# A change to a kernel

A Trainium2 kernel in raw Bass. Each change is traced through the code before it is run; then its result is given, and at the end why.

## The inputs

From the reference program:

~~~python
kernel_name = 'mk_gnn_preln_d2_gnn_r8_27dfb2'
~~~

The reference program's inputs, by name, type and shape:

~~~text
x: float32 [6250, 512]
src: int32 [100000]
dst: int32 [100000]
L0_gnn_W_src: float32 [512, 512]
L0_gnn_b_src: float32 [512]
L0_gnn_W_dst: float32 [512, 512]
L0_gnn_b_dst: float32 [512]
L0_gnn_W_val: float32 [512, 512]
L0_gnn_b_val: float32 [512]
L0_gnn_attn_l: float32 [8, 64]
L0_gnn_attn_r: float32 [8, 64]
L1_gnn_W1: float32 [512, 512]
L1_gnn_b1: float32 [512]
L1_gnn_W2: float32 [512, 512]
L1_gnn_b2: float32 [512]
~~~

## The kernel

This version passes the check below. Parts that the changes do not touch are left out, as marked.

~~~python
import numpy as np
import concourse.bass as bass
from concourse import mybir
from contextlib import ExitStack
F32 = mybir.dt.float32
BF16 = mybir.dt.bfloat16
F16 = mybir.dt.float16
I32 = mybir.dt.int32
ALU = mybir.AluOpType
ACT = mybir.ActivationFunctionType
AX = mybir.AxisListType
ds = bass.ds
P = 128
N, E, D, H = 6250, 100000, 512, 8
F = D // H
KC = D // P
TILES = -(-N // P)
NP = TILES * P
LAST = N - (TILES - 1) * P
J = -(-E // P)
EP = J * P
SLOTS = 8
BANKS = 4
AW = D + H
class Cut:
    def __init__(self, chunks):
        self.chunks = chunks
        self.edges = chunks * P
        self.groups = EP // self.edges
        self.slots = SLOTS // chunks
        unroll = 2 * self.slots
        self.steps = -(-(self.groups + TILES - 1) // unroll) * unroll
        self.blocks = -(-self.steps // P)
CUT = Cut(2)
CHUNK_BLOCKS = -(-J // P)
UNITS = J // 2
RING = (6, 8)
SIXTH = -(-2 ** 16 // 6)
GE = CUT.edges
GROUPS = CUT.groups
SP = CUT.steps
XL = 8
OS = 8
EARLY_X1 = 20
LATE_X1 = 16
IDX = 24
PER_IDX = IDX // 2
GPAD = -(-J // IDX) * IDX
LAG = 2
OFFS = 8
MSGS = 3
PAIRS = 3
WB = 12
ROW = 391
ROWS = EP // ROW
SEEK = 7
HALF = 24
XACT = 3
AHEAD = 8
GCOLS = 250
PCOLS = J - GCOLS
PB = -(-PCOLS // P)
Q = 4
ZW = 184
KT = 4
NA = -(-TILES // KT)
EARLY = 16
V1 = 9
V_AT = (V1 + 18, V1 + 25)
EXP_AT = (V1 + 31, V1 + 32)
W_AT = (V1 + 36, V1 + 37, V1 + 37, V1 + 38, V1 + 39, V1 + 39, TILES, TILES)
HT = 4
ER_LOAD = 104
RDEN = 8
XR = 4
SHORT = 3
BIG = 1e38
EPS = 1e-5
SLOPE = 0.2
class Step:
    def __init__(self, k, j, count, inner, turn=None):
        self.k, self.j, self.count, self.inner, self.turn = k, j, count, inner, turn
    def live(self, lag=0):
        return self.inner or 0 <= self.k - lag < self.count
    def past(self, n, lag=0):
        return self.inner or self.k - lag >= n
def pipelined(eng, count, unroll, lag, body, tail=0):
    lo = -(-(lag + unroll) // unroll) * unroll
    hi = lo + (count - tail - lo) // unroll * unroll
    for k in range(lo):
        body(Step(k, k % unroll, count, False, k // unroll))
    if hi > lo:
        with eng.Fori(0, (hi - lo) // unroll) as i:
            for j in range(unroll):
                body(Step(i * unroll + (lo + j), j, count, True, i + lo // unroll))
    for k in range(max(lo, hi), count + lag):
        body(Step(k, k % unroll, count, False, k // unroll))
def build(nc, x, src, dst, W_src, b_src, W_dst, b_dst, W_val, b_val, attn_l, attn_r, W1, b1, W2, b2, out):
    ctx = ExitStack()
    with ctx:
        def sb(name, shape, dt=F32):
            return ctx.enter_context(nc.sbuf_tensor(name, shape, dt))
        def ps(name, shape):
            return ctx.enter_context(nc.psum_tensor(name, shape, F32))
        def sem(name):
            return ctx.enter_context(nc.semaphore(name))
        def dram(name, shape, dt=F32):
            return nc.dram_tensor(name, shape, dt, kind="Internal").ap()
# ... lines 109 to 154 left out
        need_i = sb("need_i", [P, CUT.blocks], I32)
        slotcol_i = [sb(f"slotcol_i_{name}", [P, CUT.blocks], I32) for name in ("gat", "gcn")]
        ends_row = sb("ends_row", [1, UNITS + 1], I32)
# ... lines 158 to 202 left out
        def late_slot(k):
            return 2 * ((UNITS - RING[1] + k % LATE_X1 // 2) % RING[1]) + k % 2
        def x1_early(t):
            return early_x1[:, t, :] if t < 8 else rows[:, t - 8, :] if t < 16 else wmat[:, t - 16, 0:D]
        class Region:
            def __init__(self, ap):
                self.ap, self.at = ap, 0
            def __call__(self, n):
                self.at += n
                assert self.at <= self.ap.shape[1]
                return self.ap[:, self.at - n:self.at]
# ... lines 214 to 253 left out
        def low_blocks():
            whole, rest = divmod(PCOLS, P)
            blocks = [((misc, hist_ps)[lo // BANKS], lo, min(BANKS, whole - lo), P) for lo in range(0, whole, BANKS)]
            return blocks + [(sum_ps[0], whole, 1, rest)] * (rest > 0)
        def ht_out(slot):
            return rows[:, (4, 5, 0, 1)[slot], :]
        def acc(t):
            return big[:, ds(t * AW, D)]
        def first(t):
            return big[:, ds(t * D, D)]
# ... lines 264 to 270 left out
        ends_kept, tabs_kept, tabs_in, chunks_in = map(sem, ("ends_kept", "tabs_kept", "tabs_in", "chunks_in"))
# ... lines 272 to 329 left out
        def slot_total(t, par, per=16):
            return (t - par) * (per // 2) + per
        def all_landed(eng, pair, count):
            for b in range(2):
                n = sum(1 for k in range(count) if k // AHEAD % 2 == b)
                if n:
                    eng.wait_ge(pair[b], 16 * n)
        def all_kept(eng, pair, per=16):
            eng.wait_ge(pair[0], per * ((TILES + 1) // 2))
            eng.wait_ge(pair[1], per * (TILES // 2))
        def all_placed(eng):
            eng.wait_ge(w_placed, 2 * CUT.blocks)
            eng.wait_ge(w_placed_odd, 2 * CUT.blocks)
        waits_passed = {eng: sem(f"waits_passed_{eng}") for eng in ("pool", "dve")}
        def wait_alone(name, eng, which, value):
            eng.wait_ge(which, value)
            eng.sem_inc(waits_passed[name], 1)
        def on_all(vec):
            return vec.rearrange("(a n) -> a n", a=1).broadcast_to([P, D])
# ... lines 349 to 352 left out
        def _(dve):
            def did(ins):
                prep[0] += 1
                ins.then_inc(dve_prep, 1)
                dve.wait_ge(dve_prep, prep[0])
            def issue(ins):
                prep[0] += 1
                ins.then_inc(dve_prep, 1)
            def settle():
                dve.wait_ge(dve_prep, prep[0])
            def turned():
                pe_steps[0] += 1
                dve.wait_ge(pe_prep, pe_steps[0])
# ... lines 366 to 374 left out
            def statistics(chunks):
                for c in chunks:
                    dve.wait_ge(x_in[c], 16)
                    with dve.Fori(0, 2) as i:
                        for n in range(XL // 2):
                            t = i * (XL // 2) + (c * XL + n)
                            dve.bn_stats(stat[:, t, :], first(t)).then_inc(stat_set, 1)
# ... lines 382 to 414 left out
            def find_rows(g):
                at = slice(g * SEEK, (g + 1) * SEEK)
                if rows_counted[0]:
                    dve.wait_ge(counted, rows_counted[0])
                for t in range(at.start, at.stop):
                    issue(dve.tensor_scalar(below[:, t % SEEK, 0:ROWS - 1], hist_ps[:, 0:ROWS - 1], node[:, t:t + 1], None,
                                            ALU.is_lt, ALU.add, accum_out=row_of[:, t:t + 1]))
                settle()
                did(dve.tensor_copy(er_idx[:, at], row_of[:, at]))
                marks[f"rows{g}"] = prep[0]
            def count_in_rows(g):
                dve.wait_ge(seek_in[g % 2], 16 * SEEK * (g // 2 + 1))
                if rows_counted[0]:
                    dve.wait_ge(counted, rows_counted[0])
                rows_counted[0] += SEEK
                for t in range(g * SEEK, (g + 1) * SEEK):
                    dve.tensor_scalar(below[:, t % SEEK, 0:ROW], seek_ring[:, t % (2 * SEEK), :], node[:, t:t + 1], None,
                                      ALU.is_lt, ALU.add, accum_out=in_row[:, t:t + 1]).then_inc(counted, 1)
            def group_rows():
                dve.wait_ge(firsts_in, 32)
                (first_i, last_i), row = g_i, g_row
                counted, summed = first_i.bitcast(F32), last_i.bitcast(F32)
                did(dve.memset(row[:, 0, :], 1e6))
                did(dve.memset(row[:, 1, :], 0.0))
                did(dve.tensor_scalar(first_i, first_i, 7, None, ALU.arith_shift_right))
                did(dve.tensor_scalar(last_i, last_i, 7, None, ALU.arith_shift_right))
                did(dve.tensor_copy(row[:, 1, 0:GROUPS], first_i))
                did(dve.tensor_copy(row[:, 0, 0:GROUPS], last_i))
                did(dve.scalar_tensor_tensor(counted, row[:, 0, 0:GROUPS], 1.0, row[:, 1, 0:GROUPS], ALU.add, ALU.subtract))
                did(dve.tensor_tensor_scan(summed, ones[0:1, 0:1].to_broadcast([1, GROUPS]), counted, 0.0, ALU.mult, ALU.add))
                did(dve.tensor_tensor(row[:, 0, 0:GROUPS], summed, counted, ALU.subtract))
                did(dve.tensor_copy(first_i, summed))
                marks["ends_of_units"] = prep[0]
                did(dve.tensor_tensor(summed, row[:, 1, 0:GROUPS], row[:, 0, 0:GROUPS], ALU.subtract))
                did(dve.tensor_copy(row[:, 1, 0:1], summed[:, 0:1]))
                did(dve.tensor_tensor(row[:, 1, 1:GROUPS], summed[:, 1:GROUPS], summed[:, 0:GROUPS - 1], ALU.subtract))
            turned()
            for g in range(4):
                find_rows(g)
            statistics(range(HALF // XL, TILES // XL))
            dve.wait_ge(x_in[TILES // XL], 16)
            dve.bn_stats(stat[:, TILES - 1, :], first(TILES - 1)).then_inc(stat_set, 1)
            dve.wait_ge(stat_set, TILES)
            moments(1, slice(HALF, TILES))
            for g in range(2):
                count_in_rows(g)
            for g in range(4, TILES // SEEK):
# ... lines 462 to 467 left out
            for bank, lo in zip(mm, range(0, TILES, D // (2 * H))):
                n = min(D // (2 * H), TILES - lo)
                dve.tensor_tensor(eler[:, lo:lo + n, :], bank[:, 0:n * 2 * H].rearrange("p (t q) -> p t q", q=2 * H),
                                  blr[:, :].unsqueeze(1).to_broadcast([P, n, 2 * H]), ALU.add).then_inc(eler_set, 1)
# ... lines 472 to 475 left out
            def split(at, to):
                as_is = lambda ap: ap[:, 0:whole * KT, :].rearrange("p (a k) h -> p a k h", k=KT)
                parts = el_parts[:, at, :, :, :]
                return ((parts[:, :, :, 0:whole].rearrange("p k h a -> p a k h"), as_is(to)),
                        (parts[:, 0, :, whole], to[:, whole * KT, :]))
# ... lines 481 to 491 left out
            dve.wait_ge(counted, TILES)
            did(dve.scalar_tensor_tensor(small[:, 1, :], row_of, float(ROW), in_row, ALU.mult, ALU.add))
            marks["pos"] = prep[0]
            dve.wait_ge(edges_in, 16)
# ... lines 496 to 501 left out
            did(dve.tensor_tensor(hist[:, :], small[:, 2, :], small[:, 1, :], ALU.subtract))
            did(dve.tensor_scalar(hist[:, :], hist[:, :], 0.0, None, ALU.max))
            marks["hist"] = prep[0]
            did(dve.tensor_copy(small[:, 0, :], node_i[:, :]))
# ... lines 506 to 514 left out
            turned()
            for bank, lo, n, rows_in in low_blocks():
                issue(dve.tensor_copy(low_T[0:rows_in, lo:lo + n, :], bank[0:rows_in, 0:n * P].rearrange("p (b n) -> p b n", n=P)))
            settle()
            marks["low_T"] = prep[0]
            dve.wait_ge(step_of_set, 1)
            blocks = CUT.blocks
            turned()
            did(dve.memset(g_val, 1.0))
            did(dve.tensor_copy(g_first, tr[0][:, 0:blocks]))
            did(dve.tensor_copy(g_val[:, :, 1], tr[0][:, blocks:2 * blocks]))
            for g in range(blocks):
                issue(dve.tensor_scalar(g_from[:, g, :], step_of, g_first[:, g:g + 1], None, ALU.is_ge))
            settle()
            marks["from"] = prep[0]
            turned()
            cols = stepcols[:, :, :]
            did(dve.tensor_copy(cols[:, 0:2, :], tr[1][:, 0:2 * blocks].rearrange("p (b v) -> p v b", v=2)))
            did(dve.tensor_scalar(gidx[:, :], cols[:, 0, :], -1.0, None, ALU.add))
            marks["gidx"] = prep[0]
            did(dve.tensor_copy(need_i[:, :], cols[:, 0, :]))
            did(dve.tensor_scalar(slotcol_i[0][:, :], gidx[:, :], float(SIXTH), None, ALU.mult))
            did(dve.tensor_scalar(slotcol_i[0][:, :], slotcol_i[0][:, :], 16, None, ALU.arith_shift_right))
            did(dve.tensor_copy(cols[:, 4, :], slotcol_i[0][:, :]))
            did(dve.scalar_tensor_tensor(cols[:, 5, :], cols[:, 4, :], -float(RING[0]), cols[:, 0, :], ALU.mult, ALU.add))
            did(dve.tensor_scalar(slotcol_i[0][:, :], cols[:, 5, :], -1.0, float(2 * AW), ALU.add, ALU.mult))
            did(dve.tensor_scalar(slotcol_i[1][:, :], gidx[:, :], RING[1] - 1, None, ALU.bitwise_and))
            did(dve.tensor_scalar(slotcol_i[1][:, :], slotcol_i[1][:, :], float(2 * D), None, ALU.mult))
            did(dve.tensor_tensor(cols[:, 4, :], cols[:, 1, :], stepf[:, 0:blocks], ALU.add))
            did(dve.tensor_scalar(tile0[:, :], cols[:, 4, :], float(P), None, ALU.mult))
            did(dve.tensor_scalar(cols[:, 5, :], cols[:, 4, :], float(TILES - 1), float(AW), ALU.min, ALU.mult))
            marks["slots"] = prep[0]
            turned()
            did(dve.memset(slot_i[0:1, 0:LAG], 0))
            did(dve.tensor_copy(slot_i[0:1, LAG:LAG + blocks * P], mm[0][0:1, 0:blocks * P]))
            marks["slots_out"] = prep[0]
# ... lines 551 to 620 left out
            def scores(at):
                did(dve.tensor_tensor(el[:, at, :], el[:, at, :], top[:, at, :], ALU.add))
                did(dve.scalar_tensor_tensor(el[:, at, :], el[:, at, :], SLOPE, el[:, at, :], ALU.mult, ALU.max))
# ... lines 624 to 646 left out
            for i, (side, b) in enumerate(turns):
# ... lines 648 to 650 left out
                if side == "dst":
                    got = tr[i % 2][:, :].rearrange("p (b c w) -> p b w c", b=2, c=2)
                    for k in range(2):
                        n_w = min(P, SP - (b + k) * P)
                        at = slice((b + k) * P * 2, ((b + k) * P + n_w) * 2)
                        issue(dve.tensor_copy(ndrel[:, at].rearrange("p (w c) -> p w c", c=2), got[:, k, 0:n_w, :]))
                else:
                    n = min(D, J - b * P)
                    issue(dve.tensor_copy(src_group[:, b * P:b * P + n], tr[i % 2][:, 0:n]))
            settle()
# ... lines 661 to 663 left out
            def top_local(h):
                issue(dve.tensor_tensor_scan(top[:, late, h], pen[:, late], el[:, late, h], top[:, PCOLS - 1, h:h + 1],
                                             ALU.add, ALU.max))
            carries(top_local, False)
            marks["top"] = prep[0]
            def back_local(h):
                issue(dve.tensor_tensor_scan(top[:, ::-1, h], pen[:, 1:J + 1][:, ::-1], top[:, ::-1, h], -BIG,
                                             ALU.add, ALU.max))
            carries(back_local, True)
            for half, at in enumerate(halves):
# ... lines 674 to 679 left out
            for b in range(CUT.blocks):
                n_w = min(P, SP - b * P)
                for q in range(4):
                    i = 4 * b + q
# ... lines 684 to 686 left out
                                        tr[0][:, :].rearrange("p (q w) -> p w q", q=4)[:, 0:n_w, :]).then_inc(w_placed, 1)
            all_placed(dve)
            dve.wait_ge(v_sum, TILES)
            did(dve.memset(big[:, scanned:ringed], 0.0))
            def load_offs(k):
                return nc.values_load_multi_w_load_instructions(
                    slot_i[0:1, ds(k, OFFS)], engines=(mybir.EngineType.DVE,), min_val=0,
                    max_val=(TILES - 1) * AW, skip_runtime_bounds_check_because="clamped when the table is made")[1]
            def aggregate_weighted(a):
                offs, need, slot = [None], [None], [None]
                def step(s):
                    if s.j % OFFS == 0:
                        if s.live():
                            _, need[0] = nc.values_load_multi_w_load_instructions(
                                need_row[:, ds(s.turn * WB + s.j // 2, OFFS // 2)],
                                engines=(mybir.EngineType.DVE,), min_val=1, max_val=UNITS)
                            _, slot[0] = nc.values_load_multi_w_load_instructions(
                                slot_row[0][:, ds(s.k, OFFS)], engines=(mybir.EngineType.DVE,), min_val=0,
                                max_val=(RING[0] - 1) * 2 * AW, skip_runtime_bounds_check_because="masked when the table is made")
                        offs[0] = load_offs(s.k)
                    if s.live():
                        weights = w_ps[s.j // WB][:, s.j % WB, :].rearrange("p (c h) -> p c h", c=2)
                        if s.j % WB == 0:
                            dve.wait_ge(w_ps_set, s.turn * 2 + (s.j // WB + 1))
                        if s.j % 2 == 0:
                            dve.wait_ge(a["rows_ready"], need[0][s.j % OFFS // 2])
                        got = rows_wmat[:, ds(slot[0][s.j % OFFS], 2 * AW)].rearrange("p (c n) -> p c n", c=2)
                        dve.tensor_tensor(msgs[:, s.j % MSGS, :, 0:D].rearrange("p c (h f) -> p c h f", f=F),
                                          got[:, :, 0:D].rearrange("p c (h f) -> p c h f", f=F),
                                          weights.unsqueeze(3).to_broadcast([P, 2, H, F]), ALU.mult).then_inc(msg_set, 1)
                    if s.live(LAG):
                        w, bank = s.k - LAG, (s.j - LAG) % PAIRS
                        dve.wait_ge(a["step_sum"], w + 1)
                        if s.past(1, LAG):
                            dve.wait_ge(a["acc_added"], 2 * w)
                        o = offs[0][s.j % OFFS]
                        for half, bank_ps in enumerate((sum_ps[bank], half_ps[bank])):
                            part = big[:, ds(o + half * (AW // 2), AW // 2)]
                            dve.tensor_tensor(part, part, bank_ps[:, 0:AW // 2], ALU.add).then_inc(a["acc_added"], 1)
                pipelined(dve, SP, 2 * WB, LAG, step)
            def aggregate(a):
                offs = [None]
                def step(s):
                    if s.j % OFFS == 0:
                        offs[0] = load_offs(s.k)
                    if s.live(LAG):
                        w, bank = s.k - LAG, (s.j - LAG) % BANKS
                        dve.wait_ge(a["step_sum"], w + 1)
                        if s.past(1, LAG):
                            dve.wait_ge(a["acc_added"], w)
                        o = offs[0][s.j % OFFS]
                        dve.tensor_tensor(big[:, ds(o, D)], big[:, ds(o, D)], sum_ps[bank][:, :], ALU.add).then_inc(a["acc_added"], 1)
                pipelined(dve, SP, OFFS, LAG, step)
            dve.wait_ge(tabs_in, 64)
            dve.wait_ge(big_zeroed, 1)
            aggregate_weighted(agg[0])
            def bank_out(m, s, lag):
                if s.live(lag):
                    t, par = s.k - lag, (s.j - lag) % 2
                    dve.wait_ge(m["turned"], t + 1)
                    if s.past(2, lag):
                        dve.wait_ge(m["summed"], t - 1)
                    dve.tensor_copy(rows[:, 4 + par, :], tr[par][:, :]).then_inc(m["hT_set"], 1)
            dve.wait_ge(bval_in, 16)
            dve.wait_ge(agg[0]["acc_added"], 2 * SP)
            den = big[:, :].rearrange("p (t n) -> p t n", n=AW)[:, :, D:AW]
            def invert(lo, hi, before):
                dve.tensor_scalar(rden[:, lo:hi, :], den[:, lo:hi, :], 1e-16, None, ALU.max).then_inc(rden_set, 1)
                dve.wait_ge(rden_set, before + 1)
                dve.reciprocal(rden[:, lo:hi, :], rden[:, lo:hi, :]).then_inc(rden_set, 1)
                dve.wait_ge(rden_set, before + 2)
            invert(0, RDEN, 0)
            def begin_tile(s):
                t = s.k
                a_t = acc(t).rearrange("p (h f) -> p h f", f=F)
                dve.tensor_tensor(a_t, a_t, rden[:, t, :].unsqueeze(2).to_broadcast([P, H, F]),
                                  ALU.mult).then_inc(xr_scaled, 1)
                dve.wait_ge(xr_in[s.j], (t - s.j) * (16 // XR) + (16 + xr_before[s.j]))
                dve.scalar_tensor_tensor(xr_ring[:, s.j, :], bias[:, :], ind[:, ds(t, 1)], xr_ring[:, s.j, :],
                                         ALU.mult, ALU.add).then_inc(xb_set, 1)
            def tile_moments(t, par):
                wait_alone("dve", dve, x1_set, t + 1)
                dve.bn_stats(x1_stats[:, par, :], acc(t)).then_inc(x1_stat, 1)
                wait_alone("dve", dve, x1_stat, t + 1)
                dve.bn_aggr(mv[:, par, :], x1_stats[:, par, :]).then_inc(x1_var, 1)
            def tile_scale(t, par, reused):
                dve.wait_ge(x1_std, t + 1)
                if reused:
                    dve.wait_ge(mids[0]["h_set"], t - 1)
                dve.reciprocal(rstd[:, par:par + 1], std[:, par:par + 1]).then_inc(x1_rstd, 1)
                dve.wait_ge(x1_rstd, t + 1)
                dve.tensor_scalar(nmr[:, par:par + 1], mv[:, par, 0:1], rstd[:, par:par + 1], -1.0,
                                  ALU.mult, ALU.mult).then_inc(x1_nmr, 1)
# ... lines 780 to 800 left out
            def between(s):
                if s.live():
                    t = s.k
                    dve.scalar_tensor_tensor(acc(t), acc(t), dinv[:, ds(t, 1)], bias[:, :],
                                             ALU.mult, ALU.add).then_inc(mids[1]["y_set"], 1)
                bank_out(mids[1], s, 2)
                if s.live(4):
                    t = s.k - 4
                    dve.wait_ge(mids[1]["seeded"], t + 1)
                    dve.scalar_tensor_tensor(acc(t), b2_row, small[:, 6, ds(t, 1)], acc(t),
                                             ALU.mult, ALU.add).then_inc(b_added, 1)
# ... lines 812 to 815 left out
            def finish(t, x1):
                dve.wait_ge(relu_set, t + 1)
                dve.tensor_tensor(acc(t), acc(t), x1, ALU.add).then_inc(out_set, 1)
# ... lines 819 to 822 left out
            for k in range(TILES - EARLY_X1):
                if k >= LATE_X1 and k % 2 == 0:
                    n = 1 + (k - LATE_X1) // 2
                    dve.wait_ge(x1_in[n], 16 * min(2, TILES - EARLY_X1 - k) + x1_before[n])
                finish(k + EARLY_X1, gcn_ring[:, late_slot(k), :])
        def load_x(eng, c):
            eng.dma_start(big[:, c * XL * D:(c + 1) * XL * D].rearrange("p (t d) -> p t d", d=D),
                          x[c * XL * P:(c + 1) * XL * P, :].rearrange("(t p) d -> p t d", p=P)).then_inc(x_in[c], 16)
        @block.sync
        def _(sp):
# ... lines 833 to 843 left out
            def load_firsts(s):
                with nc.allow_non_contiguous_dma(reason="first and last dst of every group"):
                    sp.dma_start(g_i[s], dst_rows[:, s * (GE - 1):s * (GE - 1) + 1].rearrange(
                        "g e -> e g")).then_inc(firsts_in, 16)
# ... lines 848 to 862 left out
            for t in range(TILES):
# ... lines 864 to 875 left out
                if t == 36:
                    with nc.allow_non_contiguous_dma(reason="single dst at the borders of partitions"):
                        sp.dma_start(edgecols_i[1:P, 0:1], dst_flat[0:P - 1, J - 1:J]).then_inc(borders_in, 16)
                        sp.dma_start(edgecols_i[0:P - 1, 1:2], dst_flat[1:P, 0:1]).then_inc(borders_in, 16)
# ... lines 880 to 895 left out
            by_block = low_tab.rearrange("(b r) n -> r b n", r=P)
            for bank, lo, n, rows_in in low_blocks():
                sp.dma_start(by_block[0:rows_in, lo:lo + n, :], low_T[0:rows_in, lo:lo + n, :]).then_inc(low_kept, 16)
            sp.wait_ge(low_kept, 16 * len(low_blocks()))
            def load_tabs():
                sp.wait_ge(ends_kept, 16)
                sp.wait_ge(tabs_kept, 48)
                sp.dma_start(ends_row[:, 0:UNITS], ends_tab).then_inc(tabs_in, 16)
                for n in range(2):
                    sp.dma_start(slot_row[n], slot_tab[n].rearrange("b p -> (b p)")[0:SP].rearrange(
                        "(a n) -> a n", a=1)).then_inc(tabs_in, 16)
                with nc.allow_non_contiguous_dma(reason="the count of every second step"):
                    sp.dma_start(need_row, need_tab.rearrange("b p -> (b p)")[0:SP].rearrange(
                        "(a n two) -> a n two", a=1, two=2)[:, :, 1]).then_inc(tabs_in, 16)
            def load_idx(at, b):
                sp.dma_start(row_idx[:, b, :], src_group[:, ds(at, IDX)]).then_inc(idx_in[b], 16)
            def load_x1(k):
                done = x1_in[0] if k < LATE_X1 else x1_in[1 + (k - LATE_X1) // 2]
                t = k + EARLY_X1
                sp.dma_start(gcn_ring[:, late_slot(k), :], x1_tab[t * P:(t + 1) * P, :]).then_inc(done, 16)
            def relay(a, done, refill=False):
                units, freed, free = a["units"], a["freed"], [None]
                def step(s):
                    g, u = s.k, s.j % units
                    sp.wait_ge(a["rows_in"][u], s.turn * (2 * PER_IDX // units * 32) + (s.j // units * 32 + 32 + a["rows_before"][u]))
                    sp.sem_inc(a["rows_ready"], 1)
                    if s.j % PER_IDX == 0 and (s.inner or g + PER_IDX < UNITS):
                        load_idx((s.turn * 2 + (s.j // PER_IDX + 1)) * IDX, (s.j // PER_IDX + 1) % 2)
                    if s.j % 4 == 0:
                        lo = freed if not s.inner and g == 0 else 0
                        n = 4 if s.inner else min(4, UNITS - g)
                        _, ends = nc.values_load_multi_w_load_instructions(
                            ends_row[:, ds(g + lo - freed, n - lo)], engines=(mybir.EngineType.SP,), min_val=1,
                            max_val=SP)
                        free[0] = (None,) * lo + tuple(ends)
                    if s.past(freed):
                        sp.wait_ge(done, free[0][s.j % 4])
                        sp.sem_inc(a["slot_free"], 1)
                        if refill and not s.inner and g - freed >= UNITS - units:
                            for c in range(2):
                                load_x1(2 * (g - freed - (UNITS - units)) + c)
                pipelined(sp, UNITS, 2 * PER_IDX, 0, step)
                if refill:
                    sp.wait_ge(done, SP)
                    for k in range(LATE_X1 - 2 * freed, LATE_X1):
                        load_x1(k)
            def load_low(s):
                if s.past(4):
                    sp.wait_ge(src_hot_set, (s.k - 3) * (KT - 1))
                    sp.wait_ge(far_dist, s.k - 3)
                if not s.inner and s.k == ER_LOAD:
                    all_landed(sp, er_scattered, TILES)
                    sp.dma_start(er.rearrange("p j h -> p (j h)"),
                                 er_tab[0:EP, :].rearrange("(p j) h -> p (j h)", j=J)).then_inc(er_in, 16)
                sp.dma_start(low_all[:, s.j, :], low_tab[ds(s.k * Q, Q), :].rearrange("q n -> (q n)").rearrange(
                    "(a n) -> a n", a=1).broadcast_to([P, Q * P])).then_inc(low_in[s.j], 16)
            pipelined(sp, PCOLS // Q, 4, 0, load_low, tail=PCOLS // Q - ER_LOAD)
            with nc.allow_non_contiguous_dma(reason="one step of the tables per partition"):
                sp.dma_start(need_tab.rearrange("b p -> p b"), need_i[:, :]).then_inc(tabs_kept, 16)
                for n in range(2):
                    sp.dma_start(slot_tab[n].rearrange("b p -> p b"), slotcol_i[n][:, :]).then_inc(tabs_kept, 16)
            sp.wait_ge(dve_prep, marks["tables"])
            load_idx(0, 0)
            all_landed(sp, el_in, GCOLS)
            load_tabs()
            by_part = w_tab.rearrange("g n -> (g n)").rearrange("(p n) -> p n", p=P)
            for half, at in enumerate(halves):
                at = slice(at.start * H, at.stop * H)
                sp.wait_ge(w_exp, half + 1)
                sp.dma_start(by_part[:, at], edge[:, at]).then_inc(w_kept, 16)
            relay(agg[0], msg_set)
            load_idx(0, 0)
            sp.wait_ge(msg_set, SP)
            sp.wait_ge(agg[0]["onehot_set"], SP)
            def load_xr(t, slot):
                sp.dma_start(xr_ring[:, slot, :], x[ds(t * P, P), :]).then_inc(xr_in[slot], 16)
            for t in range(2):
                load_xr(t, t)
            sp.dma_start(wmat[:, :, 0:D], W1.rearrange("(k p) n -> p k n", p=P)).then_inc(mids[0]["w_in"], 16)
            for t in range(2, XR):
                load_xr(t, t)
            def keep_table(m, tab, s, lag):
                if s.live(lag):
                    t, par = s.k - lag, (s.j - lag) % 2
                    sp.wait_ge(m["tab_set"], t + 1)
                    sp.dma_start(tab[ds(t * P, P), :], rows[:, 6 + par, :]).then_inc(m["kept"][par], 16)
            def residual(s):
                if s.live(2):
                    t = s.k - 2
                    sp.wait_ge(x1_set, t + 1)
                    sp.dma_start(x1_tab[ds(t * P, P), :], acc(t)).then_inc(x1_kept[s.j % 2], 16)
                    ahead = t + XR
                    if s.inner or ahead < TILES - 1:
                        load_xr(ahead, (s.j + 2) % XR)
                    elif ahead == TILES - 1:
                        sp.dma_start(xr_ring[0:LAST, ahead % XR, :], x[ahead * P:N, :]).then_inc(xr_in[ahead % XR], 16)
                keep_table(mids[0], h2_tab, s, 5)
# ... lines 993 to 996 left out
            sp.dma_start(b2_row, on_all(b2)).then_inc(b_in[1], 16)
            sp.wait_ge(mids[0]["summed"], TILES)
            sp.dma_start(wmat[:, :, 0:D], W2.rearrange("(k p) n -> p k n", p=P)).then_inc(mids[1]["w_in"], 16)
            all_kept(sp, x1_kept)
            relay(agg[1], agg[1]["step_sum"])
            load_idx(0, 0)
            for t in range(8):
                sp.dma_start(x1_early(t), x1_tab[t * P:(t + 1) * P, :]).then_inc(x1_early_in, 16)
            def between(s):
                keep_table(mids[1], h3_tab, s, 0)
# ... lines 1007 to 1012 left out
            for t in range(TILES):
                sp.wait_ge(out_set, t + 1)
                n = min(P, N - t * P)
                sp.dma_start(out[t * P:t * P + n, :], acc(t)[0:n, :]).then_inc(out_kept, 16)
                if EARLY_X1 <= t < TILES - LATE_X1:
# ... lines 1018 to 1020 left out
        def _(pool):
# ... lines 1022 to 1052 left out
            def collect_dst():
                pool.wait_ge(dve_prep, marks["gidx"])
                for b in range(CUT.blocks):
                    pool.indirect_dma_start(dst_i_of[:, b, :], None, dst_rows,
                                            bass.IndirectOffsetOnAxis(ap=gidx[:, b:b + 1], axis=0)).then_inc(stepdst_in, 16)
            pool.wait_ge(el_kept, 16)
            pool.wait_ge(edges_in, 16)
            def collect(lo, hi):
                for n in range(lo, hi):
                    if n % AHEAD == 0 and n >= 2 * AHEAD:
                        pool.wait_ge(el_in[n // AHEAD % 2], n // (2 * AHEAD) * (16 * AHEAD))
                    at = PCOLS + n
                    pool.indirect_dma_start(el[:, at, :], None, el_tab, bass.IndirectOffsetOnAxis(
                        ap=src_flat[:, at:at + 1], axis=0)).then_inc(el_in[n // AHEAD % 2], 16)
# ... lines 1067 to 1088 left out
            def gather(tab, a, ring):
                def step(s):
                    g, u, b = s.k, s.j % a["units"], s.j // PER_IDX
                    if s.past(a["units"]):
                        wait_alone("pool", pool, a["slot_free"], g - a["units"] + 1)
                    if s.j % PER_IDX == 0:
                        wait_alone("pool", pool, idx_in[b], s.turn * 16 + (16 + a["idx_before"][b]))
                    for i in range(2):
                        n = s.j % PER_IDX * 2 + i
                        pool.indirect_dma_start(
                            ring[:, 2 * u + i, :], None, tab,
                            bass.IndirectOffsetOnAxis(ap=row_idx[:, b, n:n + 1], axis=0)).then_inc(a["rows_in"][u], 16)
                pipelined(pool, UNITS, 2 * PER_IDX, 0, step)
            pool.wait_ge(dve_prep, marks["tables"])
            all_kept(pool, v_kept)
            gather(v_tab, agg[0], gat_ring)
            def residual(s):
                if s.live():
                    t = s.k
                    wait_alone("pool", pool, xr_scaled, t + 1)
                    wait_alone("pool", pool, xb_set, t + 1)
                    pool.tensor_tensor(acc(t), acc(t), xr_ring[:, s.j, :], ALU.add).then_inc(x1_set, 1)
# ... lines 1111 to 1117 left out
        def _(act):
# ... lines 1119 to 1122 left out
            def load_ht(t, slot):
                act.dma_start(ht_ring[:, slot, :], ht_tab[ds(t, 1), :, :].rearrange("a p n -> p (a n)")).then_inc(ht_in[slot], 16)
            def deviations(n, at):
                act.wait_ge(ln_set, 9 * n + 7)
                act.activation(ln[:, 3, at], ln[:, 1, at], ACT.Sqrt, bias=epsc[:, 0:1]).then_inc(std_set, 1)
                act.wait_ge(ln_set, 9 * n + 9)
# ... lines 1129 to 1157 left out
            def value(s):
                t, par = s.k, s.j % 2
                act.wait_ge(v_sum, t + 1)
                if s.past(2):
                    act.wait_ge(v_kept[par], slot_total(t - 2, par))
                act.activation(rows[:, par, :], sm[par][:, :], ACT.Copy).then_inc(v_set, 1)
                if s.inner or t + HT < TILES:
                    load_ht(t + HT, s.j)
                act.wait_ge(v_set, t + 1)
                act.dma_start(v_tab[ds(t * P, P), :], rows[:, par, :]).then_inc(v_kept[par], 16)
# ... lines 1168 to 1170 left out
            def far(s):
                g, par = s.k, s.j % 2
                act.wait_ge(low_in[s.j], (g - s.j) * 4 + (16 + low_before[s.j]))
                act.activation(src_far[:, par, :], low_all[:, s.j, :], ACT.Abs, bias=far_id[:, 0:1]).then_inc(far_dist, 1)
                act.wait_ge(far_dist, g + 1)
                if s.past(2):
                    act.wait_ge(el_summed, g - 1)
                act.activation(src_hot[:, par, KT - 1, :], src_far[:, par, :], ACT.Relu,
                               bias=ones[:, 0:1], scale=-1.0).then_inc(far_set, 1)
            pipelined(act, PCOLS // Q, 4, 0, far)
            def exponentials(half):
                at = halves[half]
                act.wait_ge(dve_prep, marks[f"arg{half}"])
                act.activation(el[:, at, :], el[:, at, :], ACT.Exp).then_inc(w_exp, 1)
            def place_odd(n):
                b, lo = divmod(n, 2)
                n_w, q = min(P, SP - b * P), 2 * lo + 1
                if n == 0:
                    act.wait_ge(dve_prep, marks["tables"])
                    act.wait_ge(w_kept, 32)
                act.wait_ge(w_turned, 4 * b + q + 1)
                act.activation(w_step[:, b * P:b * P + n_w, 4 * q:4 * q + 4],
                               tr[1][:, :].rearrange("p (q w) -> p w q", q=4)[:, 0:n_w, :], ACT.Copy).then_inc(w_placed_odd, 1)
# ... lines 1194 to 1202 left out
            def weights_out(n, b):
                at = ds(n * WB, WB) if isinstance(n, int) and n * WB + WB <= SP or not isinstance(n, int) else slice(n * WB, SP)
                n_w = WB if not isinstance(n, int) else min(WB, SP - n * WB)
                act.activation(w_ps[b][:, 0:n_w, :], w_step[:, at, :], ACT.Copy).then_inc(w_ps_set, 1)
            def make_onehots(a):
                def step(s):
                    n = s.k
                    if s.past(1):
                        act.wait_ge(a["onehot_set"], n)
                    for c in range(2):
                        act.activation(dist[:, c, :], iota[:, :], ACT.Abs,
                                       bias=ndrel[:, ds(n * 2 + c, 1)]).then_inc(a["dist_set"], 1)
                    act.wait_ge(a["dist_set"], 2 * n + 2)
                    if s.past(2):
                        act.wait_ge(a["step_sum"], n - 1)
                    if a["weighted"]:
                        act.activation(msgs[:, s.j % MSGS, :, D:AW], w_step[:, ds(n, 1), :].rearrange("p w (c h) -> p (w c) h", c=2),
                                       ACT.Copy)
                    act.activation(onehot[:, s.j % 2, :, :], dist[:, :, :], ACT.Relu,
                                   bias=ones[:, 0:1], scale=-1.0).then_inc(a["onehot_set"], 1)
                    if a["weighted"] and s.j % WB == 2:
                        half = s.j // WB
                        batch = s.turn * 2 + (half + 1)
                        if s.inner or batch * WB < SP:
                            weights_out(batch, (half + 1) % 2)
# ... lines 1228 to 1234 left out
            def table_out(m, s, lag):
                if s.live(lag):
                    t, par = s.k - lag, (s.j - lag) % 2
                    act.wait_ge(m["summed"], t + 1)
                    if s.past(2, lag):
                        act.wait_ge(m["kept"][par], slot_total(t - 2, par))
                    act.activation(rows[:, 6 + par, :], mm[par][:, :], ACT.Copy).then_inc(m["tab_set"], 1)
                    if m is mids[0]:
                        act.wait_ge(x1_kept[par], slot_total(t, par))
                    act.activation(acc(t), mm[par][:, :], ACT.Copy, scale=2.0).then_inc(m["seeded"], 1)
            def normalized(t, par, reused):
                act.wait_ge(x1_nmr, t + 1)
                if reused:
                    act.wait_ge(mids[0]["turned"], t - 1)
                act.activation(rows[:, 2 + par, :], acc(t), ACT.Relu,
                               bias=nmr[:, par:par + 1], scale=rstd[:, par:par + 1]).then_inc(mids[0]["h_set"], 1)
            def residual(s):
                first_tiles = not s.inner and s.k < SHORT + 2
                if s.live(1):
                    t, par = s.k - 1, (s.j - 1) % 2
                    act.wait_ge(x1_var, t + 1)
                    act.activation(std[:, par:par + 1], mv[:, par, 1:2], ACT.Sqrt,
                                   bias=eps_deg[:, ds(t, 1)], scale=deg[:, ds(t, 1)]).then_inc(x1_std, 1)
                if first_tiles and 1 <= s.k <= SHORT:
                    normalized(s.k - 1, (s.k - 1) % 2, s.k >= 3)
                if s.live(2) and not (first_tiles and s.k - 2 < SHORT):
                    normalized(s.k - 2, s.j % 2, s.past(2, 2))
                table_out(mids[0], s, 4)
            pipelined(act, TILES, 2, 4, residual)
            make_onehots(agg[1])
            def between(s):
                if s.live(1):
                    t, par = s.k - 1, (s.j - 1) % 2
                    act.wait_ge(mids[1]["y_set"], t + 1)
                    if s.past(2, 1):
                        act.wait_ge(mids[1]["turned"], t - 1)
                    act.activation(rows[:, 2 + par, :], acc(t), ACT.Relu,
                                   scale=dinv[:, ds(t, 1)]).then_inc(mids[1]["h_set"], 1)
                table_out(mids[1], s, 3)
# ... lines 1274 to 1276 left out
            def finish(s):
                act.activation(acc(s.k), acc(s.k), ACT.Relu, scale=dinv[:, ds(s.k, 1)]).then_inc(relu_set, 1)
            pipelined(act, TILES, 7, 0, finish)
        @block.tensor
        def _(pe):
            pe.wait_ge(ident_set, 2)
            pe.wait_ge(dve_prep, marks["lasts"])
            pe.matmul(hist_ps[:, 0:ROWS - 1], ones[0:1, :], lasts, start=True, stop=True).then_inc(pe_prep, 1)
            def turn(bank, slot, done):
                for k in range(KC):
                    last = nc.tensor.transpose(bank[:, k * P:(k + 1) * P], rows[:, slot, k * P:(k + 1) * P], ident[:, :])
                last.then_inc(done, 1)
            def product(bank, slot, rhs, done):
                for k in range(KC):
                    last = nc.tensor.matmul(bank, rows[:, slot, k * P:(k + 1) * P], rhs(k), start=(k == 0), stop=(k == KC - 1))
                last.then_inc(done, 1)
            for k in range(TILES + 8):
                if k < TILES:
# ... lines 1295 to 1319 left out
            def value(s):
                t, par = s.k, s.j % 2
                pe.wait_ge(ht_in[s.j], (t - s.j) * 4 + 32)
                if s.past(2):
                    pe.wait_ge(v_set, t - 1)
                for k in range(KC):
                    last = pe.matmul(sm[par][:, :], ht_ring[:, s.j, k * P:(k + 1) * P], wmat[:, k, 0:D],
                                     start=(k == 0), stop=(k == KC - 1))
                last.then_inc(v_sum, 1)
            values_done = [0]
            def values(n):
                for t in range(values_done[0], values_done[0] + n):
                    value(Step(t, t % HT, TILES, False))
                values_done[0] += n
# ... lines 1334 to 1381 left out
            def turn_blocks():
                turns = [4] * (CUT.blocks // 2) + [min(4, CHUNK_BLOCKS - b) for b in range(0, CHUNK_BLOCKS, 4)]
                for i, n in enumerate(turns):
                    pe.wait_ge(dve_prep, marks[f"block{i}"])
                    for k in range(n):
                        last = pe.transpose(tr[i % 2][:, k * P:(k + 1) * P], b_f[:, i % 2, k * P:(k + 1) * P], ident[:, :])
                    last.then_inc(pe_prep, 1)
                    if i in (0, 2):
                        values(1)
# ... lines 1391 to 1418 left out
                def step(s):
                    w, bank = s.k, s.j % PAIRS
                    pe.wait_ge(a["onehot_set"], w + 1)
                    pe.wait_ge(msg_set, w + 1)
                    if s.past(PAIRS):
                        pe.wait_ge(a["acc_added"], 2 * (w - PAIRS + 1))
                    for n in range(2):
                        for bank_ps, lo, hi in ((sum_ps[bank], 0, AW // 2), (half_ps[bank], AW // 2, AW)):
                            last = pe.matmul(bank_ps[:, 0:hi - lo], onehot[:, s.j % 2, n, :], msgs[:, s.j % MSGS, n, lo:hi],
                                             start=(n == 0), stop=(n == 1))
                    last.then_inc(a["step_sum"], 1)
                pipelined(pe, SP, 4 * PAIRS, 0, step)
            def aggregate(a):
                need, slot = [None], [None]
                def step(s):
                    w, bank = s.k, s.j % BANKS
                    if s.j == 0:
                        _, need[0] = nc.values_load_multi_w_load_instructions(
                            need_row[:, ds(s.turn * (OFFS // 2), OFFS // 2)], engines=(mybir.EngineType.PE,),
                            min_val=1, max_val=UNITS)
                        _, slot[0] = nc.values_load_multi_w_load_instructions(
                            slot_row[1][:, ds(w, OFFS)], engines=(mybir.EngineType.PE,), min_val=0,
                            max_val=(RING[1] - 1) * 2 * D, skip_runtime_bounds_check_because="masked when the table is made")
                    if s.j % 2 == 0:
                        pe.wait_ge(a["rows_ready"], need[0][s.j // 2])
                    pe.wait_ge(a["onehot_set"], w + 1)
                    if s.past(BANKS):
                        pe.wait_ge(a["acc_added"], w - BANKS + 1)
                    for n in range(2):
                        last = pe.matmul(sum_ps[bank][:, :], onehot[:, s.j % 2, n, :], edge[:, ds(slot[0][s.j] + n * D, D)],
                                         start=(n == 0), stop=(n == 1))
                    last.then_inc(a["step_sum"], 1)
                pipelined(pe, SP, OFFS, 0, step)
            all_placed(pe)
            pe.wait_ge(v_set, TILES)
            aggregate_weighted(agg[0])
            def dense_layer(m, lag):
                pe.wait_ge(m["w_in"], 16)
                def step(s):
                    if s.live(lag):
                        t, par = s.k - lag, (s.j - lag) % 2
                        pe.wait_ge(m["h_set"], t + 1)
                        if s.past(2, lag):
                            pe.wait_ge(m["hT_set"], t - 1)
                        turn(tr[par], 2 + par, m["turned"])
                    if s.live(lag + 1):
                        t, par = s.k - lag - 1, (s.j - lag - 1) % 2
                        pe.wait_ge(m["hT_set"], t + 1)
                        if s.past(2, lag + 1):
                            pe.wait_ge(m["seeded"], t - 1)
                        product(mm[par][:, :], 4 + par, lambda k: wmat[:, k, 0:D], m["summed"])
                pipelined(pe, TILES, 2, lag + 1, step)
            dense_layer(mids[0], 0)
            pe.wait_ge(tabs_in, 64)
            aggregate(agg[1])
            dense_layer(mids[1], 0)
            aggregate(agg[2])
_INS = ["x", "src", "dst", "L0_gnn_W_src", "L0_gnn_b_src", "L0_gnn_W_dst", "L0_gnn_b_dst", "L0_gnn_W_val", "L0_gnn_b_val",
        "L0_gnn_attn_l", "L0_gnn_attn_r", "L1_gnn_W1", "L1_gnn_b1", "L1_gnn_W2", "L1_gnn_b2"]
def kernel(**inputs):
    import concourse.bacc as bacc
    from concourse.bass_utils import run_bass_kernel_spmd as run
    nc = bacc.Bacc("TRN2", target_bir_lowering=False, num_devices=1)
    arrays, args = {}, []
    for name in _INS:
        a = np.ascontiguousarray(inputs[name])
        arrays[name] = a
        args.append(nc.dram_tensor(name, a.shape, mybir.dt.from_np(a.dtype), kind="ExternalInput").ap())
    out = nc.dram_tensor("out", [N, D], F32, kind="ExternalOutput").ap()
    build(nc, *args, out)
    return run(nc, [arrays], core_ids=[0]).results[0]["out"]
~~~

## The check

Each version is built for the chip and then run in the instruction-level simulator with its race detector on. The run must end, and the outputs must be finite and agree with the reference within bounds. A version can fail by a data race, a semaphore race, a deadlock, NaN or inf, wrong values, a read of memory that it has not written, or a refusal by the build. The simulator fills memory that was never written with NaN and refuses most reads of bytes that still belong to an earlier tile.

## Change 1, to the kernel above

~~~diff
--- before.py
+++ after.py
@@ -48,6 +48,7 @@
 GPAD = -(-J // IDX) * IDX
 LAG = 2
 OFFS = 8
+WORD = 1023
 MSGS = 3
 PAIRS = 3
 WB = 12
@@ -443,7 +444,7 @@
                 did(dve.scalar_tensor_tensor(counted, row[:, 0, 0:GROUPS], 1.0, row[:, 1, 0:GROUPS], ALU.add, ALU.subtract))
                 did(dve.tensor_tensor_scan(summed, ones[0:1, 0:1].to_broadcast([1, GROUPS]), counted, 0.0, ALU.mult, ALU.add))
                 did(dve.tensor_tensor(row[:, 0, 0:GROUPS], summed, counted, ALU.subtract))
-                did(dve.tensor_copy(first_i, summed))
+                did(dve.tensor_scalar(first_i, summed, 1.0, float(SP), ALU.max, ALU.min))
                 marks["ends_of_units"] = prep[0]
                 did(dve.tensor_tensor(summed, row[:, 1, 0:GROUPS], row[:, 0, 0:GROUPS], ALU.subtract))
                 did(dve.tensor_copy(row[:, 1, 0:1], summed[:, 0:1]))
@@ -532,7 +533,7 @@
             did(dve.tensor_copy(cols[:, 0:2, :], tr[1][:, 0:2 * blocks].rearrange("p (b v) -> p v b", v=2)))
             did(dve.tensor_scalar(gidx[:, :], cols[:, 0, :], -1.0, None, ALU.add))
             marks["gidx"] = prep[0]
-            did(dve.tensor_copy(need_i[:, :], cols[:, 0, :]))
+            did(dve.tensor_scalar(need_i[:, :], cols[:, 0, :], 1.0, float(UNITS), ALU.max, ALU.min))
             did(dve.tensor_scalar(slotcol_i[0][:, :], gidx[:, :], float(SIXTH), None, ALU.mult))
             did(dve.tensor_scalar(slotcol_i[0][:, :], slotcol_i[0][:, :], 16, None, ALU.arith_shift_right))
             did(dve.tensor_copy(cols[:, 4, :], slotcol_i[0][:, :]))
@@ -699,7 +700,8 @@
                         if s.live():
                             _, need[0] = nc.values_load_multi_w_load_instructions(
                                 need_row[:, ds(s.turn * WB + s.j // 2, OFFS // 2)],
-                                engines=(mybir.EngineType.DVE,), min_val=1, max_val=UNITS)
+                                engines=(mybir.EngineType.DVE,), min_val=1, max_val=UNITS,
+                                skip_runtime_bounds_check_because="clamped when the table is made")
                             _, slot[0] = nc.values_load_multi_w_load_instructions(
                                 slot_row[0][:, ds(s.k, OFFS)], engines=(mybir.EngineType.DVE,), min_val=0,
                                 max_val=(RING[0] - 1) * 2 * AW, skip_runtime_bounds_check_because="masked when the table is made")
@@ -709,7 +711,7 @@
                         if s.j % WB == 0:
                             dve.wait_ge(w_ps_set, s.turn * 2 + (s.j // WB + 1))
                         if s.j % 2 == 0:
-                            dve.wait_ge(a["rows_ready"], need[0][s.j % OFFS // 2])
+                            dve.wait_ge(a["rows_ready"], need[0][s.j % OFFS // 2] & WORD)
                         got = rows_wmat[:, ds(slot[0][s.j % OFFS], 2 * AW)].rearrange("p (c n) -> p c n", c=2)
                         dve.tensor_tensor(msgs[:, s.j % MSGS, :, 0:D].rearrange("p c (h f) -> p c h f", f=F),
                                           got[:, :, 0:D].rearrange("p c (h f) -> p c h f", f=F),
@@ -917,19 +919,19 @@
                 units, freed, free = a["units"], a["freed"], [None]
                 def step(s):
                     g, u = s.k, s.j % units
-                    sp.wait_ge(a["rows_in"][u], s.turn * (2 * PER_IDX // units * 32) + (s.j // units * 32 + 32 + a["rows_before"][u]))
-                    sp.sem_inc(a["rows_ready"], 1)
-                    if s.j % PER_IDX == 0 and (s.inner or g + PER_IDX < UNITS):
-                        load_idx((s.turn * 2 + (s.j // PER_IDX + 1)) * IDX, (s.j // PER_IDX + 1) % 2)
                     if s.j % 4 == 0:
                         lo = freed if not s.inner and g == 0 else 0
                         n = 4 if s.inner else min(4, UNITS - g)
                         _, ends = nc.values_load_multi_w_load_instructions(
                             ends_row[:, ds(g + lo - freed, n - lo)], engines=(mybir.EngineType.SP,), min_val=1,
-                            max_val=SP)
+                            max_val=SP, skip_runtime_bounds_check_because="clamped when the table is made")
                         free[0] = (None,) * lo + tuple(ends)
+                    sp.wait_ge(a["rows_in"][u], s.turn * (2 * PER_IDX // units * 32) + (s.j // units * 32 + 32 + a["rows_before"][u]))
+                    sp.sem_inc(a["rows_ready"], 1)
+                    if s.j % PER_IDX == 0 and (s.inner or g + PER_IDX < UNITS):
+                        load_idx((s.turn * 2 + (s.j // PER_IDX + 1)) * IDX, (s.j // PER_IDX + 1) % 2)
                     if s.past(freed):
-                        sp.wait_ge(done, free[0][s.j % 4])
+                        sp.wait_ge(done, free[0][s.j % 4] & WORD)
                         sp.sem_inc(a["slot_free"], 1)
                         if refill and not s.inner and g - freed >= UNITS - units:
                             for c in range(2):
@@ -963,6 +965,7 @@
                 at = slice(at.start * H, at.stop * H)
                 sp.wait_ge(w_exp, half + 1)
                 sp.dma_start(by_part[:, at], edge[:, at]).then_inc(w_kept, 16)
+            sp.wait_ge(tabs_in, 64)
             relay(agg[0], msg_set)
             load_idx(0, 0)
             sp.wait_ge(msg_set, SP)
@@ -1435,12 +1438,12 @@
                     if s.j == 0:
                         _, need[0] = nc.values_load_multi_w_load_instructions(
                             need_row[:, ds(s.turn * (OFFS // 2), OFFS // 2)], engines=(mybir.EngineType.PE,),
-                            min_val=1, max_val=UNITS)
+                            min_val=1, max_val=UNITS, skip_runtime_bounds_check_because="clamped when the table is made")
                         _, slot[0] = nc.values_load_multi_w_load_instructions(
                             slot_row[1][:, ds(w, OFFS)], engines=(mybir.EngineType.PE,), min_val=0,
                             max_val=(RING[1] - 1) * 2 * D, skip_runtime_bounds_check_because="masked when the table is made")
                     if s.j % 2 == 0:
-                        pe.wait_ge(a["rows_ready"], need[0][s.j // 2])
+                        pe.wait_ge(a["rows_ready"], need[0][s.j // 2] & WORD)
                     pe.wait_ge(a["onehot_set"], w + 1)
                     if s.past(BANKS):
                         pe.wait_ge(a["acc_added"], w - BANKS + 1)
~~~

### Trace

1. The hunks in order.
- `WORD = 1023` is a new module constant.
- In `group_rows`, the cast into `first_i` becomes `tensor_scalar(first_i, summed, 1.0, float(SP), max, min)`.
- `need_i` is written by `tensor_scalar(..., 1.0, float(UNITS), max, min)` instead of a copy.
- DVE `aggregate_weighted`: the load from `need_row` skips its runtime check, and the wait on `rows_ready` takes `need & WORD`.
- SP `relay`: the load from `ends_row` moves ahead of the `rows_in` wait and skips its check; the `done` wait takes `& WORD`.
- SP: `sp.wait_ge(tabs_in, 64)` is added before `relay(agg[0], msg_set)`.
- PE `aggregate`: the `need_row` load skips its check, and the wait takes `& WORD`.

2. Constants. TILES = ceil(6250/128) = 49. J = ceil(100000/128) = 782 and EP = 100096. CUT(2) has edges 256, groups 391, slots 4, unroll 8. The steps are 391 + 48 = 439, rounded up to 440, so SP = 440 and blocks = 4. UNITS = 391. Both 440 and 391 lie below 1023, and 1023 is ten one bits, so `v & 1023` equals v for every v in 1..440. The mask changes no wait value.

3. Does the clamp on `first_i` alter a legal value? `counted` is last - first + 1 per group, and `summed` is its running sum. The first entry is at least 1. For sorted destinations the last is at most 391 + 48 = 439. The clamp range 1..440 is therefore the identity, and those of these values that `relay` loads had to satisfy the former loads' bounds `min_val=1, max_val=SP`. The values are small integers, exact in fp32, so the cast to int32 is exact.

4. Is the buffer free at that write? `counted` is a bitcast of `first_i`, and `summed` is one of `last_i`. The last reader of `counted` is `tensor_tensor(row[:, 0, 0:GROUPS], summed, counted, ALU.subtract)`, wrapped in `did`, which waits on `dve_prep` before the new write. Input and output are disjoint slices, so no overlap of halves under a two-port mode arises. The instruction has one SBUF tensor input and two immediates, legal on VectorE. One `did` replaces one `did`, so `marks["ends_of_units"]` and every later mark keep their counts.

5. The `need_i` clamp. The input is `cols[:, 0, :]`, shape [128, 4] fp32, and the output is [128, 4] int32. Entries for the 440 used steps are needed units 1..391; the old checked loads demanded exactly that range, so the clamp leaves them alone. Entries 440..511 may be altered, but `need_tab...[0:SP]` drops them. Does a later line need the unclamped value? `slotcol_i`, `gidx` and `cols[:, 5, :]` all read `cols` or `gidx`, not `need_i`. The `did` count is again unchanged.

6. DVE waits. `need_row` holds 220 entries. At k = 0, `ds(0, 4)` loads entries 0..3; at j = 8, `ds(turn * 12 + 4, 4)`; the last full load, k = 432, is turn 18, j = 0, giving 216..219, which is inside. `need[0][s.j % OFFS // 2] & WORD` indexes first and masks second. At j = 22, 22 % 8 // 2 = 3, a valid element. The loads stay behind `dve.wait_ge(tabs_in, 64)`. Skipping the check takes out only a guard whose range the clamp now enforces.

7. PE. `pe.wait_ge(tabs_in, 64)` stands before `aggregate(agg[1])`. With unroll 8 the load occurs at j = 0 only, four entries at turn * 4; the last, turn 54, is 216..219. Waits at j = 0, 2, 4, 6 use elements 0..3. All are masked within range.

8. The moved SP load: who writes `ends_row` before the new first read? `load_tabs` issues four DMAs: one to `ends_row`, two to `slot_row`, one to `need_row`, each 16 on `tabs_in`, in total 64. The first read, at g = 0, now comes before any `rows_in` wait. Issue on the same queue does not prove completion: the Trainium skill's DMA page says only the full semaphore count does. The added `sp.wait_ge(tabs_in, 64)` is that full count, and it precedes `relay(agg[0], msg_set)`. It closes this read and those of `agg[1]` later; no printed line rewrites `ends_row`.

9. Can the added wait hang? `load_tabs` already waited for `ends_kept` and `tabs_kept` before it issued, so the four DMAs depend on no further engine. SP waits behind its own issued transfers, and the two `w_kept` DMAs are already issued for ACT. No cycle is formed.

10. Does the move mismatch values with units? Trips of `relay`: lo = 24, hi = 24 + 367 // 24 * 24 = 384. At g = 0, `lo = freed`, the read is `ds(0, 4 - freed)` and `free[0]` is padded with None. At g = 4 the read starts at 4 - freed. At g = 24 (turn 1, j = 0) it starts at 24 - freed. At g = 388, n = 3, and the last column is 390 - freed, inside 392. The load is still in the same step as, and before, the `done` wait, for j % 4 == 0; for other j the value is carried as before. Only the position relative to `rows_in`, `rows_ready` and `load_idx` changes.

11. Does `load_idx` lose an order? It stays after the `rows_in` wait and `sem_inc(rows_ready)`, so the row_idx half is overwritten under the same condition. The publication of `rows_ready` and the release of `slot_free` keep their counts.

12. Registers. At j = 0 and 12 four loaded ends now live across `load_idx`, whose address is computed from the loop value. Before, four ends lived across other steps without that `load_idx`. The growth is a few registers, and bounds-check work is removed. Whether `&` on a loaded value lowers cleanly in a wait is not settled by a printed line; expressions are lowered to register operations, and the masked form is an ordinary integer one. It remains a build risk only.

13. Weighing. Every value is unchanged by clamp and mask, the semaphore counts are unchanged, and no buffer is reused earlier. The riskiest new access is the early read of `ends_row`, closed by `sp.wait_ge(tabs_in, 64)`. The remaining doubt is the build's handling of `& WORD`. The forecast is that the version passes.

Verdict before the run: it passes the check (chance of passing: 85 in 100).

### Result

The version passed the check. It also gave the right result on a Trainium2 chip.

## Why change 1 passed

A near version failed with a data race:

~~~text
RaceCondition: Single-core race (core 0)
READ(ends_row) without proper synchronization with prior op WRITE(ends_row) that updates tabs_in to 16, but this READ only waited on tabs_in >= 0. The prior op is SDMA packets on HWDGE queue of SP (qSPDynamicHW) engines 0 (#218 on engine 0).
Prior Instruction I-4901 :  SP DMACopy wait:S[tabs_kept]>=48 out=[dt.int32@ends_row_set:[[392, 1], [1, 391]]] in=[dt.int32@ends_tab_set:[[1, 1], [1, 391]]] queue=qSPDynamicHW mode=Copy oob_is_err=True cce_op=AluOpType.bypass single_packet=False ant_dge_precooked=True  update:S[tabs_in]+=16
[cut]
~~~

From that version to this one:

~~~diff
--- before.py
+++ after.py
@@ -966,4 +966,5 @@
                 sp.wait_ge(w_exp, half + 1)
                 sp.dma_start(by_part[:, at], edge[:, at]).then_inc(w_kept, 16)
+            sp.wait_ge(tabs_in, 64)
             relay(agg[0], msg_set)
             load_idx(0, 0)
~~~

`relay` now reads `ends_row` at g = 0 before its first `rows_in` wait. Four DMAs in `load_tabs`, issued earlier by SP, each add 16 to `tabs_in`, and one of them fills `ends_row`. Issue order gives nothing: the Trainium skill's DMA page says only the full increment shows that the data landed. `sp.wait_ge(tabs_in, 64)` stands directly before `relay(agg[0], msg_set)`. As 64 is the sum of all four, it cannot be met while any is short of its 16.

The near version differs by that line alone. Its message names the pair: the read of `ends_row` against the SP DMACopy I-4901, which updates `tabs_in` to 16, while the read "only waited on tabs_in >= 0".

In the kernel before the change the load followed `sp.wait_ge(a["rows_in"][u], ...)`, and no printed SP line waited on `tabs_in`. That wait likely supplied the order the checker accepted, but the printed lines do not show how it covers this DMA. The old order without a `tabs_in` wait, combined with the other edits, was not run.

The trace in hindsight. The forecast was right. Step 8 decided it: the writer, the earlier first read and the full count of 64.
Step 5 is slightly false: "Entries for the 440 used steps" were not all demanded by the checked loads. `[:, :, 1]` keeps every second one, so 220 are loaded; the clamp is still harmless.
Step 12 left open whether `& WORD` in a wait would build. The build and the run settle that. No deciding step rested on left-out lines.

To carry over. When a register load from a DMA-filled table moves ahead of a semaphore wait, find that DMA's completion semaphore and check that the reading engine waits for the total of all DMAs sharing it, or is ordered after that DMA by another wait, before the first read.
